# A change to a kernel

A Trainium2 kernel in raw Bass. Each change is traced through the code before it is run; then its result is given, and at the end why.

## The kernel

This version passes the check below. Parts that the changes do not touch are left out, as marked.

~~~python
import concourse.bass as bass
from concourse import mybir
from contextlib import ExitStack
F32 = mybir.dt.float32
BF16 = mybir.dt.bfloat16
ALU = mybir.AluOpType
ACT = mybir.ActivationFunctionType
AX = mybir.AxisListType
P = 128
C = 256
CK = C // P
CH = 512
TT = CH // P
HEADS, KVH, HD = 16, 4, 16
REP = HEADS // KVH
KW = KVH * HD
NE = 8
DI, DS, DTR = 512, 16, 16
# ... lines 19 to 23 left out
class Phase:
# ... lines 25 to 28 left out
    def sb(self, name, shape, dtype=F32):
        return self.ctx.enter_context(self.nc.sbuf_tensor(f"{self.tag}_{name}", shape, dtype))
    def sem(self, name):
        self.sems.append(self.nc.alloc_semaphore(f"{self.tag}_{name}"))
# ... lines 33 to 44 left out
def hold(eng, sem, value, passed):
    eng.wait_ge(sem, value)
    eng.sem_inc(passed, 1)
# ... lines 48 to 51 left out
def make_constants(nc, ident):
    with Phase(nc, "const") as ph:
        made = ph.sem("made")
        with nc.Block() as block:
            @block.gpsimd
            def _(pool):
                nc.gpsimd.memset(ident[:, :], 0.0).then_inc(made, 1)
                pool.wait_ge(made, 1)
                nc.gpsimd.affine_select(out=ident[:, :], in_=ident[:, :], compare_op=ALU.not_equal, fill=1.0,
                                        base=0, pattern=[[-1, P]], channel_multiplier=1).then_inc(made, 1)
                pool.wait_ge(made, 2)
def ffn_in(nc, tag, psum, ident, x, t_out, qp, kp, v_out, w_norm, wqT, wkT, wvT, B, S):
    NC = S // CH
    n_chunks = B * NC
    STORES = 16 * (TT + 3 * (CK + 1))
    with Phase(nc, tag) as ph:
        sb, sem = ph.sb, ph.sem
# ... lines 69 to 93 left out
        with nc.Block() as block:
            @block.sync
            def _(sp):
# ... lines 97 to 101 left out
                def chunk(i, last):
# ... lines 103 to 113 left out
                    for part, done in enumerate((high, mid, low)):
                        sp.wait_ge(done, 2 * (i + 1))
                        for m in range(CK):
                            heads = bass.ds(b * HEADS + m * (P // HD), P // HD)
                            sp.dma_start(qp[heads, part, :, token], q3[:, part, m, :]).then_inc(stored, 16)
# ... lines 119 to 123 left out
            def _(dve):
                def norm(i):
# ... lines 126 to 128 left out
                    hold(dve, stats, 2 * TT * i + TT, dve_passed)
# ... lines 130 to 143 left out
                    for t in range(TT):
                        nc.vector.tensor_scalar(tn[:, t, :], xs[:, t, :], mv[:, t, 0:1], rs[:, 0, t:t + 1],
                                                ALU.subtract, ALU.mult).then_inc(t_ready, 1)
# ... lines 147 to 151 left out
                def split(i):
                    dve.wait_ge(q_ps, i + 1)
                    dve.wait_ge(high, 2 * i + 1)
                    nc.vector.tensor_tensor(qr[:, :, :], psum[:, 2:4, :], q3[:, 0, :, :], ALU.subtract).then_inc(rest, 1)
                    dve.wait_ge(high, 2 * i + 2)
                    nc.vector.tensor_tensor(kr[:, :], psum[0:KW, 4, :], k3[:, 0, :], ALU.subtract).then_inc(rest, 1)
                    dve.wait_ge(stored, STORES * i)
                    dve.wait_ge(mid, 2 * i + 1)
                    nc.vector.tensor_tensor(q3[:, 2, :, :], qr[:, :, :], q3[:, 1, :, :], ALU.subtract).then_inc(low, 1)
                    dve.wait_ge(mid, 2 * i + 2)
                    nc.vector.tensor_tensor(k3[:, 2, :], kr[:, :], k3[:, 1, :], ALU.subtract).then_inc(low, 1)
                norm(0)
                def chunk(i, last):
                    if not last:
                        norm(i + 1)
                    split(i)
                looped(dve, n_chunks, chunk)
            @block.tensor
            def _(pe):
                pe.wait_ge(w_in, 64)
                def chunk(i, last):
                    pe.wait_ge(aT_sb, CK * i)
                    for t in range(TT):
                        pe.wait_ge(a_ready, TT * i + t + 1)
                        for k in range(CK):
                            ins = nc.tensor.transpose(psum[:, k, t * P:(t + 1) * P], an[:, t, k * P:(k + 1) * P],
                                                      ident[:, :])
                    ins.then_inc(aT_ps, 1)
# ... lines 180 to 182 left out
                    for m in range(CK):
                        for k in range(CK):
                            ins = nc.tensor.matmul(psum[:, 2 + m, :], wq[:, k, m * P:(m + 1) * P], aT[:, k, :],
                                                   start=k == 0, stop=k == CK - 1)
                    ins.then_inc(q_ps, 1)
                    for k in range(CK):
                        ins = nc.tensor.matmul(psum[0:KW, 4, :], wk[:, k, :], aT[:, k, :],
                                               start=k == 0, stop=k == CK - 1)
                    ins.then_inc(k_ps, 1)
                    for t in range(TT):
                        for k in range(CK):
                            ins = nc.tensor.matmul(psum[:, 5, t * KW:(t + 1) * KW], aT[:, k, t * P:(t + 1) * P],
                                                   wv[:, k, :], start=k == 0, stop=k == CK - 1)
                    ins.then_inc(v_ps, 1)
                looped(pe, n_chunks, chunk)
            @block.scalar
            def _(act):
# ... lines 200 to 204 left out
                def chunk(i, last):
                    act.wait_ge(aT_ps, i + 1)
                    act.wait_ge(v_ps, i)
                    for k in range(CK):
                        nc.scalar.activation(aT[:, k, :], psum[:, k, :], ACT.Copy, scale=wn[:, k:k + 1]).then_inc(aT_sb, 1)
# ... lines 210 to 213 left out
                    nc.scalar.activation(q3[:, 0, :, :], psum[:, 2:4, :], ACT.Copy).then_inc(high, 1)
                    act.wait_ge(k_ps, i + 1)
                    nc.scalar.activation(k3[:, 0, :], psum[0:KW, 4, :], ACT.Copy).then_inc(high, 1)
                    act.wait_ge(v_ps, i + 1)
                    nc.scalar.activation(vs[:, :, :], psum[:, 5, 0:TT * KW].rearrange("p (t n) -> p t n", n=KW),
                                         ACT.Copy).then_inc(v_ready, 1)
                    act.wait_ge(rest, 2 * i + 1)
                    nc.scalar.activation(q3[:, 1, :, :], qr[:, :, :], ACT.Copy).then_inc(mid, 1)
                    act.wait_ge(rest, 2 * i + 2)
                    nc.scalar.activation(k3[:, 1, :], kr[:, :], ACT.Copy).then_inc(mid, 1)
                root(0)
                looped(act, n_chunks, chunk)
PARTS = 6 * HD
SROWS = PARTS + 3
VW = 32
NEG = -3.0e38
def attention(nc, tag, psum, ident, qp, kp, v_in, ao, B, S):
# ... lines 231 to 237 stand in the diff
    NB = len(blocks)
    pieces = []
    for i in range(NT_Q):
        for c in range(0, i + 1, TT):
            w = min(TT, i + 1 - c) * P
            per = CH // w
            pieces += [(i, c, w, range(h, h + per)) for h in range(0, REP, per)]
    NP = len(pieces)
    PB = 4
    LAG = 2
    E0, PV0 = 1, PB - 1
    def diag(s):
        qb, kb = blocks[s]
# ... lines 251 to 295 stand in the diff
        K = [sb(f"k{p}", [SROWS, S], BF16) for p in range(NBUF)]
        V = [sb(f"v{p}", [P, S // P, VW]) for p in range(NBUF)]
        E = sb("e", [P, PB, REP, CH])
        O = sb("o", [P, CH])
        on = sb("on", [P, TT, REP, HD])
# ... lines 301 to 310 stand in the diff
        sp_passed, pool_passed, pe_passed = sem("sp_passed"), sem("pool_passed"), sem("pe_passed")
        s_ps, e_ready, masked, pv = sem("s_ps"), sem("e_ready"), sem("masked"), sem("pv")
        o_sb, oT_ps, recip, normed, stored = sem("o_sb"), sem("oT_ps"), sem("recip"), sem("normed"), sem("stored")
        BANK_O = 4
        LOADS = 160
        N_MADE = 3 * NBUF + 2
        def phase_steps(eng, step):
            step(0, 0, True)
            with eng.Fori(0, (N - 1) // NBUF) as j:
                for r in range(1, NBUF + 1):
                    step(j * NBUF + r, r % NBUF, False)
        with nc.Block() as block:
            @block.sync
            def _(sp):
                def load(it, par):
                    q, k, v = Q[par], K[par], V[par]
                    row = 0
                    for n in (3, 2, 1):
                        src = qp[bass.ds(it * REP, REP), 0:n, :, :]
                        sp.dma_start(q[row:row + n * HD, :, :], src.rearrange("h p d t -> (p d) h t")).then_inc(loaded[par], 16)
                        for r in range(n):
                            sp.dma_start(k[row + r * HD:row + (r + 1) * HD, :],
                                         kp[bass.ds(it, 1), 3 - n, :, :].rearrange("o d t -> (o d) t")).then_inc(loaded[par], 16)
# ... lines 334 to 343 stand in the diff
                    sp.dma_start(ao[bass.ds(b * S + qb * CH, CH), bass.ds(g * REP * HD, REP * HD)]
                                 .rearrange("(t p) c -> p t c", p=P),
                                 on[:, :, :, :].rearrange("p t h d -> p t (h d)")).then_inc(stored, 16)
# ... lines 347 to 365 stand in the diff
            def _(pool):
                pool.wait_ge(made, N_MADE)
                nc.gpsimd.affine_select(out=mask[:, :], in_=mask[:, :], compare_op=ALU.is_ge, fill=NEG, base=0,
                                        pattern=[[-1, P]], channel_multiplier=1).then_inc(made, 1)
                def step(it, par, first):
                    for s in range(NB):
                        if diag(s) >= 0:
                            off = diag(s) * P
                            hold(pool, e_ready, E0 + 2 * (it * NB + s + 1), pool_passed)
                            part = E[:, s % PB, :, off:off + P]
                            nc.gpsimd.affine_select(out=part, in_=part, compare_op=ALU.is_ge, fill=0.0, base=0,
                                                    pattern=[[0, REP], [1, P]], channel_multiplier=-1).then_inc(masked, 1)
                phase_steps(pool, step)
            @block.tensor
# ... lines 380 to 421 stand in the diff
                    pe.wait_ge(e_ready, E0 + 2 * (it * NB + s + 1))
                    if diag(s) >= 0:
                        n_diag = sum(diag(z) >= 0 for z in range(s + 1))
                        pe.wait_ge(masked, it * NQB * TT + n_diag)
                    if kb == 0:
                        pe.wait_ge(o_sb, it * NQB + qb)
                    for h in range(REP):
                        ins = nc.tensor.matmul(psum[32 * h:32 * h + VW, BANK_O, off:CH], V[par][:, kb, :],
# ... lines 430 to 453 stand in the diff
                            ins = nc.tensor.matmul(psum[:, h, off:CH], k[:, kb * P:(kb + 1) * P],
# ... lines 455 to 502 stand in the diff
                        for hp in range(2):
                            act.wait_ge(s_ps, 2 * (it * NB + s) + hp + 1)
                            if hp == 0:
                                act.wait_ge(pv, PV0 + it * NB + s - PB + 1)
                            nc.scalar.activation(E[:, s % PB, 2 * hp:2 * hp + 2, off:CH], psum[:, 2 * hp:2 * hp + 2, off:CH],
                                                 ACT.Exp, scale=HD ** -0.5).then_inc(e_ready, 1)
                        if s >= LAG and closes(s - LAG):
# ... lines 510 to 519 stand in the diff
                    act.wait_ge(oT_ps, it * NQB + qb)
                    nc.scalar.activation(O[:, :], psum[:, BANK_O, :], ACT.Copy).then_inc(o_sb, 1)
                phase_steps(act, step)
                output(N - 1, NB - 1)
            @block.vector
            def _(dve):
                for p in range(NBUF):
                    nc.vector.memset(V[p][:, :, HD:VW], 0.0).then_inc(made, 1)
                    nc.vector.memset(K[p][PARTS:SROWS, :], 1.0).then_inc(made, 1)
                dve.wait_ge(made, 2 * NBUF)
                for p in range(NBUF):
# ... lines 531 to 558 stand in the diff
                    dve.wait_ge(stored, 16 * (it * NQB + qb))
                    nc.vector.tensor_tensor(on[:, :, :, :], o[:, :, :, 0:HD],
# ... lines 561 to 584 stand in the diff
    ADDED0 = 6
    with Phase(nc, tag) as ph:
        sb, sem = ph.sb, ph.sem
        aos = sb("aos", [P, TT, C])
        ts = sb("ts", [P, TT, C])
        xs = [sb(f"xs{p}", [P, TT, C]) for p in range(2)]
        h = [sb(f"h{p}", [P, TT, C]) for p in range(2)]
        un = sb("un", [P, TT, C])
        aT = sb("aT", [P, CK, CH])
        uT = [sb(f"uT{p}", [P, CK, CH]) for p in range(2)]
# ... lines 595 to 616 left out
        BANK_A, BANK_O, BANK_L, BANKS_E = 0, 2, 2, (4, 5, 6, 7)
# ... lines 618 to 624 left out
        with nc.Block() as block:
            @block.sync
            def _(sp):
                def load(i, par, first=False):
                    if not first:
                        hold(sp, aT_ps, i, sp_passed)
                        hold(sp, h_ready, 2 * i, sp_passed)
                    sp.dma_start(aos[:, :, :], rows(ao, i)).then_inc(at_in, 16)
                    sp.dma_start(ts[:, :, :], rows(t_in, i)).then_inc(at_in, 16)
                    if not first:
# ... lines 635 to 642 left out
                def step(i, par, nxt):
                    if nxt:
# ... lines 645 to 650 left out
            def _(pool):
# ... lines 652 to 657 left out
            def _(pe):
                pe.wait_ge(w_in, 80)
                def project(i):
                    pe.wait_ge(at_in, 32 * (i + 1))
                    pe.wait_ge(uT_sb, CK * i)
                    for t in range(TT):
                        for k in range(CK):
                            ins = nc.tensor.transpose(psum[:, BANK_A + k, t * P:(t + 1) * P],
                                                      aos[:, t, k * P:(k + 1) * P], ident[:, :])
                    ins.then_inc(aT_ps, 1)
                    pe.wait_ge(aT_sb, CK * (i + 1))
                    pe.wait_ge(l_sb, i)
                    for t in range(TT):
                        o = psum[:, BANK_O + t // 2, (t % 2) * C:(t % 2 + 1) * C]
                        for k in range(CK):
                            ins = nc.tensor.matmul(o, aT[:, k, t * P:(t + 1) * P], wo[:, k, :],
                                                   start=k == 0, stop=k == CK - 1)
                        if t % 2:
                            ins.then_inc(o_ps, 1)
                def gate(i, par):
                    for t in range(TT):
                        pe.wait_ge(u_ready, TT * i + t + 1)
                        for k in range(CK):
                            ins = nc.tensor.transpose(psum[:, BANK_A + k, t * P:(t + 1) * P],
                                                      un[:, t, k * P:(k + 1) * P], ident[:, :])
                    ins.then_inc(uT_ps, 1)
                    pe.wait_ge(uT_sb, CK * (i + 1))
                    for t in range(TT):
                        for k in range(CK):
                            ins = nc.tensor.matmul(psum[:, BANK_L, t * NE:(t + 1) * NE], uT[par][:, k, t * P:(t + 1) * P],
                                                   wg[:, k, :], start=k == 0, stop=k == CK - 1)
                    ins.then_inc(l_ps, 1)
                def experts(i, par, tiles):
                    for t in tiles:
                        for e in range(NP):
                            n = t * NP + e
                            pe.wait_ge(added, ADDED0 + TT * NE * i + 2 * (n - 3))
                            for k in range(CK):
                                ins = nc.tensor.matmul(psum[:, BANKS_E[n % 4], :], uT[par][:, k, t * P:(t + 1) * P],
                                                       we[:, k, 2 * e:2 * e + 2, :], start=k == 0, stop=k == CK - 1)
                            ins.then_inc(e_ps, 1)
                project(0)
                gate(0, 0)
                def step(i, par, nxt):
                    if nxt:
                        project(i + 1)
                    experts(i, par, range(0, TT - 1))
                    if nxt:
# ... lines 706 to 709 left out
            def _(act):
                act.wait_ge(w_in, 80)
                def first(i, par):
                    act.wait_ge(aT_ps, i + 1)
                    act.wait_ge(o_ps, 2 * i)
                    for k in range(CK):
                        nc.scalar.activation(aT[:, k, :], psum[:, BANK_A + k, :], ACT.Copy).then_inc(aT_sb, 1)
# ... lines 717 to 726 left out
                    if not (isinstance(i, int) and i < 2):
                        act.wait_ge(e_ps, TT * NP * (i - 1))
                    for k in range(CK):
                        nc.scalar.activation(uT[par][:, k, :], psum[:, BANK_A + k, :], ACT.Copy, scale=wn[:, k:k + 1]).then_inc(uT_sb, 1)
# ... lines 731 to 733 left out
                first(0, 0)
                def step(i, par, nxt):
                    if nxt:
                        first(i + 1, 1 - par)
                phase_steps(act, step)
            @block.vector
            def _(dve):
# ... lines 741 to 743 left out
                def normalise(i, par):
                    for n in range(2):
                        dve.wait_ge(o_ps, 2 * i + n + 1)
                        dve.wait_ge(at_in, 32 * (i + 1))
                        nc.vector.tensor_tensor(h[par][:, 2 * n:2 * n + 2, :],
                                                psum[:, BANK_O + n, :].rearrange("p (t c) -> p t c", t=2),
                                                ts[:, 2 * n:2 * n + 2, :], ALU.add).then_inc(h_ready, 1)
                    dve.wait_ge(squares, TT * (i + 1))
                    nc.vector.tensor_scalar(va[:, :], ss[:, :], 1.0 / C, 1e-6, ALU.mult, ALU.add).then_inc(small, 1)
                    dve.wait_ge(small, i + 1)
                    nc.vector.reciprocal(ri[:, :], va[:, :]).then_inc(inv_var, 1)
                    dve.wait_ge(roots, i + 1)
                    dve.wait_ge(uT_ps, i)
                    for t in range(TT):
                        nc.vector.tensor_scalar(un[:, t, :], h[par][:, t, :], rs[:, t:t + 1], None, ALU.mult).then_inc(u_ready, 1)
                def choose(i, par):
                    done = [0]
                    def did(ins):
                        ins.then_inc(gated, 1)
# ... lines 763 to 770 left out
                    did(nc.vector.reduce_max(best[:, :], lg[:, :, :], AX.X))
                    did(nc.vector.tensor_copy(sel[:, :, :], best[:, :].unsqueeze(2).to_broadcast([P, TT, NE])))
                    did(nc.vector.tensor_tensor(dl[:, :, :], lg[:, :, :], sel[:, :, :], ALU.subtract))
# ... lines 774 to 817 left out
def mamba_in(nc, tag, psum, ident, x, base, xp, zs, w_norm, b_norm, inT, B, S):
    NC = S // CH
    n_chunks = B * NC
    with Phase(nc, tag) as ph:
        sb, sem = ph.sb, ph.sem
# ... lines 823 to 840 left out
        with nc.Block() as block:
            @block.sync
            def _(sp):
# ... lines 844 to 867 left out
            def _(dve):
# ... lines 869 to 907 left out
            def _(pe):
                pe.wait_ge(w_in, 48)
                def chunk(i, last):
                    pe.wait_ge(aT_sb, CK * i)
                    for t in range(TT):
                        pe.wait_ge(a_ready, TT * i + t + 1)
                        for k in range(CK):
                            ins = nc.tensor.transpose(psum[:, k, t * P:(t + 1) * P], an[:, t, k * P:(k + 1) * P],
# ... lines 916 to 918 left out
                    for m in range(DM):
                        for half, bank, read, made in ((0, 2, x_ready, x_ps), (1, 4, z_ready, z_ps)):
                            if not (isinstance(i, int) and i == 0 and m < 2):
                                pe.wait_ge(read, DM * i + m - 1)
                            at = half * DI + m * P
                            for k in range(CK):
                                ins = nc.tensor.matmul(psum[:, bank + m % 2, :], wi[:, k, at:at + P], aT[:, k, :],
# ... lines 926 to 934 left out
            def _(act):
# ... lines 936 to 954 left out
def mamba_scan(nc, tag, psum, ident, reverse, xp, zs, y_other, y_out, conv_w, conv_b, xprojT, dtT, dt_b, a_log, d_w, B, S):
    NC = S // CH
    N = B * NC
    BC = 2 * DS
# ... lines 959 to 961 left out
    BANK_A = 4
# ... lines 963 to 971 left out
        sb, sem = ph.sb, ph.sem
# ... lines 973 to 1021 left out
                def store(i):
                    hold(sp, y_ready, DM * (i + 1), sp_passed)
                    sp.dma_start(cols(y_out, place(i)), yo[:, :, :]).then_inc(stored, 16)
# ... lines 1025 to 1162 left out
                    def split(at):
                        act.wait_ge(xp_ps, i + 1)
                        act.wait_ge(bc_rest, i)
                        nc.scalar.activation(xd[:, :], psum[0:BC + DTR, at, :], ACT.Copy).then_inc(xd_sb, 1)
                        act.wait_ge(xd_sb, i + 1)
                        nc.scalar.activation(bc[par][0:BC, :], xd[0:BC, :], ACT.Copy).then_inc(bc_high, 1)
# ... lines 1169 to 1254 left out
                    def split():
                        dve.wait_ge(bc_high, i + 1)
                        nc.vector.tensor_tensor(rest[:, :], xd[0:BC, :], bc[par][0:BC, :], ALU.subtract).then_inc(bc_rest, 1)
                        dve.wait_ge(bc_rest, i + 1)
                        nc.vector.tensor_copy(mid0[:, :], rest[:, :]).then_inc(made, 1)
# ... lines 1260 to 1326 left out
        sb, sem = ph.sb, ph.sem
# ... lines 1328 to 1331 left out
        w_in, loaded = sem("w_in"), [sem("loaded_even"), sem("loaded_odd")]
# ... lines 1333 to 1378 left out
def macaron_block(nc, x, out, f, m, B, S):
    NT, N = B * S, B * S // CH
# ... lines 1381 to 1391 left out
        psum = ctx.enter_context(nc.psum_tensor("psum", [P, 8, CH], F32))
        ident = ctx.enter_context(nc.sbuf_tensor("ident", [P, P], F32))
# ... lines 1394 to 1405 left out
def kernel(**inputs):
# ... lines 1407 to 1410 left out
    B, S, _ = a["L0_attn_x"].shape
    turned = lambda w: np.ascontiguousarray(np.swapaxes(w, -1, -2))
# ... lines 1413 to 1437 left out
~~~

## The check

Each version is built for the chip and then run in the instruction-level simulator with its race detector on. The run must end, and the outputs must be finite and agree with the reference within bounds. A version can fail by a data race, a semaphore race, a deadlock, NaN or inf, wrong values, a read of memory that it has not written, or a refusal by the build. The simulator fills memory that was never written with NaN and refuses most reads of bytes that still belong to an earlier tile. The race detector takes semaphore waits and drains, with what follows from them, as order. Queue order serves between TensorE's matmuls and transposes, except in the row-tile case below; on another engine it does not order a compute instruction's write after an earlier compute instruction's read, whatever the distance. It also counts as data races, when nothing orders them, two engines on one PSUM bank and 32-partition quadrant, reads included; two matmuls from different row tiles of one tiling mode into one bank and quadrant; and two Pool instructions in which different Q7 cores both read or both write the same 16 partitions, the cores being counted from each operand's start partition. A wait on an engine's compute instruction covers its earlier compute instructions. Most reads of SBUF or PSUM bytes last written under another tensor's name are refused, padding included.

## Change 1, to the kernel above

~~~diff
--- before.py
+++ after.py
@@ -231,7 +231,6 @@
     NT_Q = S // P
     NQB = S // CH
     N = B * KVH
-    MROWS = REP * NT_Q
     NBUF = 3
     assert N > 1 and (N - 1) % NBUF == 0
     blocks = [(qb, kb) for qb in range(NQB) for kb in range(TT * (qb + 1))]
@@ -251,45 +250,72 @@
         return kb - TT * qb
     def closes(s):
         return s >= 0 and blocks[s][1] == TT * (blocks[s][0] + 1) - 1
-    M_END = NB - 5 if NB >= 10 else 1
-    M_TURN = M_END
-    M_MID = M_TURN + 1
-    span = [CH - max(diag(s), 0) * P + 64 for s in range(NB)]
-    cost = [w * len(heads) + 90 for _, _, w, heads in pieces]
-    before = [0]
-    for s in range(NB):
-        due = sum(cost) * sum(span[:s + 1]) / sum(span[:M_END])
-        n = before[-1]
-        while n < NP and sum(cost[:n + 1]) <= due + 1:
-            n += 1
-        before.append(n)
-    assert before[M_END] == NP
-    share = [pieces[before[s]:before[s + 1]] for s in range(NB)]
-    uses = []
-    for s in range(NB):
-        uses += [("piece", n) for n in range(before[s], before[s + 1])]
+    HALF = NT_Q // 2
+    MR = REP * HALF
+    NP0 = sum(i < HALF for i, _, _, _ in pieces)
+    s_half = next(s for s in range(NB) if blocks[s][0] == NQB // 2)
+    D = max(1, s_half - 4)
+    width = [CH - max(diag(s), 0) * P for s in range(NB)]
+    def back_close(s):
         back = s - LAG - 1
         if back >= 0 and closes(back):
-            uses += [("out", blocks[back][0])]
-        elif back < 0 and closes(NB + back):
-            uses += [("out", NQB - 1)]
-        uses += [("max", 0)] * (s == M_TURN)
-    uses += [("gap", 0)] * (-len(uses) % 3)
-    place = {use: n for n, use in enumerate(uses)}
-    turn_bank = lambda use: 5 + place[use] % 3
+            return blocks[back][0]
+        if back < 0 and closes(NB + back):
+            return NQB - 1
+        return None
+    def spread(todo, steps, beside):
+        work = [w * len(heads) + 64 for _, _, w, heads in (pieces[n] for n in todo)]
+        room = [7 * width[s] + 400 for s in steps]
+        total, got, cum, out = sum(work) + sum(beside[s] for s in steps), 0, 0, []
+        used = 0
+        for k, s in enumerate(steps):
+            used += beside[s]
+            due = total * sum(room[:k + 1]) / sum(room)
+            n = got
+            while n < len(todo) and used + work[n] <= due + 1:
+                used += work[n]
+                n += 1
+            if s == steps[-1]:
+                n = len(todo)
+            out.append(todo[got:n])
+            got = n
+        return out
+    beside = [900 * (back_close(s) is not None) for s in range(NB)]
+    steps = list(range(NB))
+    turned = [0]
+    for s in steps:
+        turned.append(turned[-1] + 7 * width[s] + 400)
+    PUTS = 16 * 3 * REP
+    T = NP - NP * turned[D] // turned[NB]
+    assert NP0 < T < NP
+    head = spread(list(range(T)), steps[D:], beside)
+    tails = {False: spread(list(range(T, NP)), steps[:D], beside), True: spread(list(range(NP0, NP)), steps[:D], beside)}
+    F0 = D + next(k for k, todo in enumerate(head) if NP0 - 1 in todo)
+    TURN1, TURN0 = D, max(F0, D) + 1
+    assert TURN0 + 1 < NB
+    def share(first, s):
+        return [("tail", n) for n in tails[first][s]] if s < D else [("head", n) for n in head[s - D]]
+    U = {}
+    for first in (False, True):
+        uses = []
+        for s in range(NB):
+            uses += share(first, s)
+            qb = back_close(s)
+            if qb is not None and not (first and s <= LAG):
+                uses += [("out", qb)]
+            uses += [("max", 1)] * (s == TURN1) + [("max", 0)] * (s == TURN0)
+        U[first] = [("gap", 0)] * (-len(uses) % 3) + uses
+    place = {first: {use: n for n, use in enumerate(U[first])} for first in U}
+    turn_bank = lambda first, use: 5 + place[first][use] % 3
     def out_of(it, qb):
         return it - 1 if qb == NQB - 1 else it
-    def used_before(it, use):
-        n = place[use] - 3
-        for _ in range(len(uses)):
-            at, kind = (it, uses[n]) if n >= 0 else (it - 1, uses[n + len(uses)])
-            early = isinstance(it, int) and ((kind[0] == "out" and out_of(at, kind[1]) < 0) or at < -1 or (at == -1 and kind[0] == "out"))
-            if kind[0] != "gap" and not early:
-                return at, kind
-            n -= 3
-            if n < -len(uses):
-                return None
-        return None
+    def used_before(first, it, use):
+        n = place[first][use] - 3
+        if n >= 0 and U[first][n][0] != "gap":
+            return it, U[first][n]
+        if first:
+            return None
+        return it - 1, U[False][-3:][place[first][use] % 3]
     with Phase(nc, tag) as ph:
         sb, sem = ph.sb, ph.sem
         Q = [sb(f"q{p}", [SROWS, REP, S], BF16) for p in range(NBUF)]
@@ -301,10 +327,10 @@
         rec = sb("rec", [P, TT, REP])
         mask = sb("mask", [P, P], BF16)
         identb = sb("identb", [P, P], BF16)
-        mx = sb("mx", [P, REP, NT_Q, NQB])
-        nm = sb("nm", [P, MROWS])
-        m3 = sb("m3", [MROWS, 3, P], BF16)
-        mr = sb("mr", [MROWS, P])
+        mx = sb("mx", [P, REP, 2, HALF, NQB])
+        nm = sb("nm", [P, REP, HALF])
+        m3 = sb("m3", [MR, 3, P], BF16)
+        mr = sb("mr", [MR, P])
         made, loaded = sem("made"), [sem(f"loaded{p}") for p in range(NBUF)]
         m_ps, m_red, n_max, mT_ps = sem("m_ps"), sem("m_red"), sem("n_max"), sem("mT_ps")
         m_high, m_rest, m_mid, m_low, m_in = sem("m_high"), sem("m_rest"), sem("m_mid"), sem("m_low"), sem("m_in")
@@ -334,10 +360,12 @@
                         row += n * HD
                     sp.dma_start(v[:, :, 0:HD], v_in[bass.ds(it, 1), :, :].rearrange("o (n p) d -> p (o n) d", p=P)
                                  ).then_inc(loaded[par], 16)
-                def put_maxima(it, par):
+                def put_maxima(it, par, g):
                     for p_ in range(3):
-                        sp.wait_ge((m_high, m_mid, m_low)[p_], it + 1)
-                        sp.dma_start(Q[par][PARTS + p_:PARTS + p_ + 1, :, :], m3[:, p_, :]).then_inc(m_in, 16)
+                        sp.wait_ge((m_high, m_mid, m_low)[p_], 2 * it + g + 1)
+                        for h in range(REP):
+                            sp.dma_start(Q[par][PARTS + p_:PARTS + p_ + 1, h, g * HALF * P:(g + 1) * HALF * P],
+                                         m3[h * HALF:(h + 1) * HALF, p_, :]).then_inc(m_in, 16)
                 def store(it, qb):
                     b, g = it // KVH, it % KVH
                     sp.wait_ge(normed, it * NQB + qb + 1)
@@ -347,19 +375,24 @@
                 sp.wait_ge(made, N_MADE + 1)
                 for it in range(NBUF - 1):
                     load(it, it)
-                put_maxima(0, 0)
+                put_maxima(0, 0, 0)
                 def step(it, par, first):
                     if not first:
                         store(it - 1, NQB - 1)
                         hold(sp, pv, PV0 + it * NB, sp_passed)
                     load((it + 2) % N, (par + 2) % NBUF)
-                    for qb in range(NQB - 1):
-                        store(it, qb)
-                    put_maxima(it + 1, (par + 1) % NBUF)
+                    for s in range(NB):
+                        if s == TURN1 + 1:
+                            put_maxima(it, par, 1)
+                        if s == TURN0 + 1:
+                            put_maxima(it + 1, (par + 1) % NBUF, 0)
+                        qb = back_close(s)
+                        if qb is not None and qb < NQB - 1:
+                            store(it, qb)
                 phase_steps(sp, step)
                 store(N - 1, NQB - 1)
                 sp.wait_ge(stored, 16 * NQB * N)
-                sp.wait_ge(m_in, 48 * (N + 1))
+                sp.wait_ge(m_in, PUTS * (2 * N + 1))
                 for p in range(NBUF):
                     sp.wait_ge(loaded[p], LOADS * len(range(p, N + 2, NBUF)))
             @block.gpsimd
@@ -380,42 +413,41 @@
             def _(pe):
                 pe.sem_inc(pv, PV0)
                 pe.wait_ge(made, N_MADE + 1)
-                def bank_is_free(it, use):
-                    found = used_before(it, use)
+                def bank_is_free(first, it, use):
+                    found = used_before(first, it, use)
                     if found is None:
                         return
                     at, (kind, n) = found
-                    if kind == "piece":
+                    if kind == "tail":
+                        pe.wait_ge(m_red, at * NP + n + 1)
+                    elif kind == "head":
                         pe.wait_ge(m_red, (at + 1) * NP + n + 1)
                     elif kind == "out":
                         pe.wait_ge(normed, out_of(at, n) * NQB + n + 1)
                     elif kind == "max":
-                        pe.wait_ge(m_high, at + 2)
-                        pe.wait_ge(m_rest, at + 2)
-                def maxima(it, par, first, todo, beside=True):
+                        pe.wait_ge(m_high, 2 * (at + 1 - n) + n + 1)
+                        pe.wait_ge(m_rest, 2 * (at + 1 - n) + n + 1)
+                def maximum(par, n, turn):
                     q, k = Q[par], K[par]
-                    if first == 0 and todo:
-                        pe.wait_ge(loaded[par], LOADS * (it // NBUF + 1))
-                    for n, (i, c, w, heads) in enumerate(todo, first):
-                        turn = turn_bank(("piece", n))
-                        if beside:
-                            bank_is_free(it - 1, ("piece", n))
-                        else:
-                            same = [j for j in range(n) if turn_bank(("piece", j)) == turn]
-                            if same:
-                                pe.wait_ge(m_red, same[-1] + 1)
-                        for j, h in enumerate(heads):
-                            at = psum[:, turn, j * w:(j + 1) * w]
-                            is_diag = c + TT > i
-                            ins = nc.tensor.matmul(at, q[0:PARTS, h, i * P:(i + 1) * P], k[0:PARTS, c * P:c * P + w],
-                                                   start=True, stop=not is_diag)
-                            if is_diag:
-                                ins = nc.tensor.matmul(psum[:, turn, (j + 1) * w - P:(j + 1) * w], identb[:, :], mask[:, :],
-                                                       start=False, stop=True)
-                        ins.then_inc(m_ps, 1)
-                def turn_maxima(it):
-                    hold(pe, n_max, it + 1, pe_passed)
-                    nc.tensor.transpose(psum[0:MROWS, turn_bank(("max", 0)), 0:P], nm[:, :], ident[:, :]).then_inc(mT_ps, 1)
+                    i, c, w, heads = pieces[n]
+                    for j, h in enumerate(heads):
+                        at = psum[:, turn, j * w:(j + 1) * w]
+                        is_diag = c + TT > i
+                        ins = nc.tensor.matmul(at, q[0:PARTS, h, i * P:(i + 1) * P], k[0:PARTS, c * P:c * P + w],
+                                               start=True, stop=not is_diag)
+                        if is_diag:
+                            ins = nc.tensor.matmul(psum[:, turn, (j + 1) * w - P:(j + 1) * w], identb[:, :], mask[:, :],
+                                                   start=False, stop=True)
+                    ins.then_inc(m_ps, 1)
+                def maxima(first, it, par, todo):
+                    for kind, n in todo:
+                        if (kind, n) == ("head", 0):
+                            pe.wait_ge(loaded[(par + 1) % NBUF], LOADS * ((it + 1) // NBUF + 1))
+                        bank_is_free(first, it, (kind, n))
+                        maximum(par if kind == "tail" else (par + 1) % NBUF, n, turn_bank(first, (kind, n)))
+                def turn_maxima(it, g, turn):
+                    hold(pe, n_max, 2 * it + g + 1, pe_passed)
+                    nc.tensor.transpose(psum[0:MR, turn, 0:P], nm[:, :, :].rearrange("p h i -> p (h i)"), ident[:, :]).then_inc(mT_ps, 1)
                 def weighted(it, par, s):
                     qb, kb = blocks[s]
                     off = max(diag(s), 0) * P
@@ -430,24 +462,29 @@
                                                E[:, s % PB, h, off:CH], start=kb == 0, stop=closes(s),
                                                tile_position=(0, 32 * h))
                     ins.then_inc(pv, 1)
-                def turn_output(it, qb, at):
+                def turn_output(it, qb, turn):
                     pe.wait_ge(o_sb, it * NQB + qb + 1)
-                    if at is not None:
-                        bank_is_free(at, ("out", qb))
-                    for t in range(TT):
-                        ins = nc.tensor.transpose(psum[:, turn_bank(("out", qb)), t * P:(t + 1) * P], O[:, t * P:(t + 1) * P], ident[:, :])
+                    for t in range(TT):
+                        ins = nc.tensor.transpose(psum[:, turn, t * P:(t + 1) * P], O[:, t * P:(t + 1) * P], ident[:, :])
                     ins.then_inc(oT_ps, 1)
-                for s in range(NB):
-                    maxima(0, 0, before[s], share[s], beside=False)
-                turn_maxima(0)
+                pe.wait_ge(loaded[0], LOADS)
+                for n in range(NP0):
+                    if n >= 3:
+                        pe.wait_ge(m_red, n - 2)
+                    maximum(0, n, 5 + n % 3)
+                turn_maxima(0, 0, 5)
+                pe.wait_ge(m_high, 1)
+                pe.wait_ge(m_rest, 1)
                 def step(it, par, first):
                     q, k = Q[par], K[par]
-                    nxt = (par + 1) % NBUF
                     last = (par + 2) % NBUF
-                    pe.wait_ge(m_in, 48 * (it + 1))
                     for s in range(NB):
                         qb, kb = blocks[s]
                         off = max(diag(s), 0) * P
+                        if s == 0:
+                            pe.wait_ge(m_in, PUTS * (2 * it + 1))
+                        if s == s_half:
+                            pe.wait_ge(m_in, PUTS * (2 * it + 2))
                         def score(h):
                             if h % 2 == 0:
                                 pe.wait_ge(e_ready, E0 + 2 * (it * NB + s) + h // 2 - 1)
@@ -455,48 +492,51 @@
                                                    q[:, h, qb * CH + off:(qb + 1) * CH], start=True, stop=True)
                             if h % 2:
                                 ins.then_inc(s_ps, 1)
-                        cut = [before[s] + len(share[s]) * n // 4 for n in range(5)]
+                        todo = share(first, s)
+                        cut = [len(todo) * n // 4 for n in range(5)]
                         def some_maxima(n):
-                            maxima(it + 1, nxt, cut[n], pieces[cut[n]:cut[n + 1]])
+                            maxima(first, it, par, todo[cut[n]:cut[n + 1]])
                         score(0)
                         score(1)
                         some_maxima(0)
                         score(2)
+                        some_maxima(1)
                         score(3)
-                        some_maxima(1)
                         some_maxima(2)
                         if s >= LAG:
                             weighted(it, par, s - LAG)
                         elif not first:
                             weighted(it - 1, last, NB + s - LAG)
                         some_maxima(3)
-                        back = s - LAG - 1
-                        if back >= 0 and closes(back):
-                            turn_output(it, blocks[back][0], it)
-                        elif back < 0 and closes(NB + back) and not first:
-                            turn_output(it - 1, NQB - 1, it)
-                        if s == M_TURN:
-                            bank_is_free(it, ("max", 0))
-                            turn_maxima(it + 1)
+                        out = back_close(s)
+                        if out is not None and not (first and s <= LAG):
+                            bank_is_free(first, it, ("out", out))
+                            turn_output(out_of(it, out), out, turn_bank(first, ("out", out)))
+                        if s == TURN1:
+                            bank_is_free(first, it, ("max", 1))
+                            turn_maxima(it, 1, turn_bank(first, ("max", 1)))
+                        if s == TURN0:
+                            bank_is_free(first, it, ("max", 0))
+                            turn_maxima(it + 1, 0, turn_bank(first, ("max", 0)))
                 phase_steps(pe, step)
                 for s in range(NB - LAG, NB):
                     weighted(N - 1, (N - 1) % NBUF, s)
-                pe.wait_ge(m_red, (N + 1) * NP)
-                pe.wait_ge(m_rest, N + 1)
+                pe.wait_ge(m_red, N * NP + T)
+                pe.wait_ge(m_rest, 2 * N + 1)
                 pe.wait_ge(normed, N * NQB - 1)
-                turn_output(N - 1, NQB - 1, None)
+                turn_output(N - 1, NQB - 1, 5)
             @block.scalar
             def _(act):
-                def split_high(it):
-                    act.wait_ge(mT_ps, it + 1)
-                    act.wait_ge(m_in, 48 * it)
-                    nc.scalar.activation(m3[:, 0, :], psum[0:MROWS, turn_bank(("max", 0)), 0:P], ACT.Copy).then_inc(m_high, 1)
-                def split_middle(it):
-                    act.wait_ge(m_rest, it + 1)
+                def split_high(it, g, turn):
+                    act.wait_ge(mT_ps, 2 * it + g + 1)
+                    act.wait_ge(m_in, PUTS * (2 * it + g))
+                    nc.scalar.activation(m3[:, 0, :], psum[0:MR, turn, 0:P], ACT.Copy).then_inc(m_high, 1)
+                def split_middle(it, g):
+                    act.wait_ge(m_rest, 2 * it + g + 1)
                     nc.scalar.activation(m3[:, 1, :], mr[:, :], ACT.Copy).then_inc(m_mid, 1)
                 act.sem_inc(e_ready, E0)
-                split_high(0)
-                split_middle(0)
+                split_high(0, 0, 5)
+                split_middle(0, 0)
                 def step(it, par, first):
                     for s in range(NB):
                         off = max(diag(s), 0) * P
@@ -510,10 +550,14 @@
                             output(it, s - LAG)
                         elif s < LAG and closes(NB + s - LAG) and not first:
                             output(it - 1, NB + s - LAG)
-                        if s == M_TURN:
-                            split_high(it + 1)
-                        if s == M_MID:
-                            split_middle(it + 1)
+                        if s == TURN1:
+                            split_high(it, 1, turn_bank(first, ("max", 1)))
+                        if s == TURN1 + 1:
+                            split_middle(it, 1)
+                        if s == TURN0:
+                            split_high(it + 1, 0, turn_bank(first, ("max", 0)))
+                        if s == TURN0 + 1:
+                            split_middle(it + 1, 0)
                 def output(it, s):
                     qb = blocks[s][0]
                     act.wait_ge(pv, PV0 + it * NB + s + 1)
@@ -531,28 +575,29 @@
                     nc.vector.memset(V[p][:, :, HD:HD + 1], 1.0).then_inc(made, 1)
                 nc.vector.memset(mask[:, :], 0.0).then_inc(made, 1)
                 nc.vector.tensor_copy(identb[:, :], ident[:, :]).then_inc(made, 1)
-                nc.vector.memset(mx[:, :, :, :], NEG).then_inc(recip, 1)
-                def reduce(it, first, todo):
-                    for n, (i, c, w, heads) in enumerate(todo, first):
-                        dve.wait_ge(m_ps, it * NP + n + 1)
-                        if n == 0:
-                            dve.wait_ge(n_max, it)
-                        nc.vector.reduce_max(mx[:, heads[0]:heads[-1] + 1, i, c // TT],
-                                             psum[:, turn_bank(("piece", n)), 0:len(heads) * w].rearrange("p (h w) -> p h w", w=w),
-                                             AX.X).then_inc(m_red, 1)
-                def negate(it):
-                    dve.wait_ge(m_red, (it + 1) * NP)
-                    dve.wait_ge(mT_ps, it)
-                    nc.vector.tensor_reduce(nm[:, :], mx[:, :, :, :].rearrange("p h i c -> p (h i) c"), AX.X, ALU.max,
-                                            negate=True).then_inc(n_max, 1)
-                def split(it):
-                    dve.wait_ge(m_high, it + 1)
-                    nc.vector.tensor_tensor(mr[:, :], psum[0:MROWS, turn_bank(("max", 0)), 0:P], m3[:, 0, :], ALU.subtract).then_inc(m_rest, 1)
-                    dve.wait_ge(m_mid, it + 1)
+                nc.vector.memset(mx[:, :, :, :, :], NEG).then_inc(recip, 1)
+                def reduce(it, n, turn):
+                    i, c, w, heads = pieces[n]
+                    dve.wait_ge(m_ps, it * NP + n + 1)
+                    if n == 0 and not (isinstance(it, int) and it == 0):
+                        dve.wait_ge(n_max, 2 * it - 1)
+                    if n == NP0:
+                        dve.wait_ge(n_max, 2 * it)
+                    nc.vector.reduce_max(mx[:, heads[0]:heads[-1] + 1, i // HALF, i % HALF, c // TT],
+                                         psum[:, turn, 0:len(heads) * w].rearrange("p (h w) -> p h w", w=w),
+                                         AX.X).then_inc(m_red, 1)
+                def negate(it, g):
+                    dve.wait_ge(m_red, it * NP + (NP if g else NP0))
+                    dve.wait_ge(mT_ps, 2 * it + g)
+                    nc.vector.tensor_reduce(nm[:, :, :], mx[:, :, g, :, :], AX.X, ALU.max, negate=True).then_inc(n_max, 1)
+                def split(it, g, turn):
+                    dve.wait_ge(m_high, 2 * it + g + 1)
+                    nc.vector.tensor_tensor(mr[:, :], psum[0:MR, turn, 0:P], m3[:, 0, :], ALU.subtract).then_inc(m_rest, 1)
+                    dve.wait_ge(m_mid, 2 * it + g + 1)
                     nc.vector.tensor_tensor(m3[:, 2, :], mr[:, :], m3[:, 1, :], ALU.subtract).then_inc(m_low, 1)
-                def normalise(it, qb):
+                def normalise(it, qb, turn):
                     dve.wait_ge(oT_ps, it * NQB + qb + 1)
-                    o = psum[:, turn_bank(("out", qb)), :].rearrange("p (t h d) -> p t h d", t=TT, h=REP)
+                    o = psum[:, turn, :].rearrange("p (t h d) -> p t h d", t=TT, h=REP)
                     dve.wait_ge(normed, it * NQB + qb)
                     nc.vector.reciprocal(rec[:, :, :], o[:, :, :, HD]).then_inc(recip, 1)
                     dve.wait_ge(recip, it * NQB + qb + 2)
@@ -561,24 +606,27 @@
                                             rec[:, :, :].unsqueeze(3).to_broadcast([P, TT, REP, HD]), ALU.mult
                                             ).then_inc(normed, 1)
                 dve.wait_ge(recip, 1)
-                for s in range(NB):
-                    reduce(0, before[s], share[s])
-                negate(0)
-                split(0)
+                for n in range(NP0):
+                    reduce(0, n, 5 + n % 3)
+                negate(0, 0)
+                split(0, 0, 5)
                 def step(it, par, first):
                     for s in range(NB):
-                        reduce(it + 1, before[s], share[s])
-                        back = s - LAG - 1
-                        if back >= 0 and closes(back):
-                            normalise(it, blocks[back][0])
-                        elif back < 0 and closes(NB + back) and not first:
-                            normalise(it - 1, NQB - 1)
-                        if s == M_END - 1:
-                            negate(it + 1)
-                        if s == M_MID:
-                            split(it + 1)
+                        for kind, n in share(first, s):
+                            reduce(it if kind == "tail" else it + 1, n, turn_bank(first, (kind, n)))
+                        out = back_close(s)
+                        if out is not None and not (first and s <= LAG):
+                            normalise(out_of(it, out), out, turn_bank(first, ("out", out)))
+                        if s == D - 1:
+                            negate(it, 1)
+                        if s == F0:
+                            negate(it + 1, 0)
+                        if s == TURN1 + 1:
+                            split(it, 1, turn_bank(first, ("max", 1)))
+                        if s == TURN0 + 1:
+                            split(it + 1, 0, turn_bank(first, ("max", 0)))
                 phase_steps(dve, step)
-                normalise(N - 1, NQB - 1)
+                normalise(N - 1, NQB - 1, 5)
 def ffn_out(nc, tag, psum, ident, ao, t_in, x, x_out, w_norm, woT, gateT, expT, n_chunks):
     NP = NE // 2
     GATE = 13
~~~

### Trace

**Step 1. Hunks in order.**
- Head: `MROWS`, `M_END`, `M_TURN`, `M_MID` go. `HALF`, `MR`, `NP0`, `D`, `T`, `F0`, `TURN1`, `TURN0`, `share`, `U`, `place`, `used_before` come. PSUM banks 5 to 7 rotate by `place % 3`.
- Tiles: `mx`, `nm`, `m3`, `mr` are reshaped to halves.
- sync: `put_maxima` runs per half and head; `m_in` now counts `PUTS` = 192.
- tensor: `bank_is_free`, `maximum`, `maxima`, `turn_maxima`, `turn_output`, a new prologue, and waits at `s == 0` and `s == s_half`.
- scalar: `split_high` and `split_middle` twice per step.
- vector: `reduce`, `negate`, `split`, `normalise` with new counts and places.

**Step 2. Tiles and operands.** `mx[:, :, g, :, :]` is [P, REP, HALF, NQB], reduced on X into `nm` [P, REP, HALF]. `nm` is contiguous, so its view transposes into `psum[0:MR, ...]`, with MR = 4·HALF. Rows h·HALF to (h+1)·HALF of `m3` hold head h. `put_maxima` sends them to HALF·P columns of one Q row, so element counts agree. `mx` is filled by the memset, and `dve.wait_ge(recip, 1)` orders it.

**Step 3. Counts.** `negate(it, g)` is `n_max` number 2it+g+1. `reduce` at n = 0 waits for 2it−1, which is `negate(it-1, 0)`. At n = NP0 it waits for 2it, which is `negate(it-1, 1)`. The second write of each half of `mx` therefore follows its read. `negate(it, g)` waits `mT_ps` at 2it+g, so the previous transpose has finished reading `nm`. `m_red` for tails of `it` and heads of `it+1` runs on without a gap: T..NP−1, then 0..T−1. In `bank_is_free`, "max" gives 2it+2 for n = 1 and 2(it+1)+1 for n = 0, which are the right split numbers.

**Step 4. Does the ring join between steps?** Gaps stand in front, so each list length is a multiple of 3 and its last three uses lie in banks 5, 6, 7. A use at place 0 to 2 looks back to `U[False][-3:][place % 3]`, the right bank. For the first step `used_before` returns None, and `pe.wait_ge(m_high, 1)` with `pe.wait_ge(m_rest, 1)` covers the prologue, since the vector engine's split comes after its reductions. This join is consistent.

**Step 5. Can a bank wait of TensorE depend on a VectorE instruction that stands behind work TensorE has not issued?** The vector step issues every reduction of `share(first, s)`, then `normalise`, then the negates, and only then
`if s == TURN1 + 1: split(...)` and `if s == TURN0 + 1: split(...)`.
The max use is the last use of its step in `U`. The third use after it has the same bank. Its TensorE wait is `pe.wait_ge(m_rest, ...)`, incremented by that split. So three or more uses in step TURN1+1 or TURN0+1 would close a cycle. The sequence length S comes from the shape of `L0_attn_x`, which is unseen, so sizes are tried by hand.

**Step 6. S = 1024 (NQB 2, NB 12).** Per tile i the pieces number 1, 2, 4, 4, 5, 6, 8, 8, so NP = 38 and NP0 = 11. `s_half` = 4, so D = 1. The `turned` total is 37056 and `turned[1]` is 3984, so T = 38 − 4 = 34. Head work is 30·576 + the 448-sized ones: pieces 3 to 6 and the four of i = 6 weigh 448. The first figure needs correcting: 26·576 + 8·448 = 18560. `beside` adds 900 at s = 2 and s = 6, giving 20360 over a room of 33072.
- s=1: due 1901, pieces 0–2. s=2: due 3250, piece 3 and out(1). Only two uses follow max(1), so TURN1 survives.
- s=3: due 4048, pieces 4, 5. s=4: due 6501, pieces 6–9.
- s=5: due 8953, pieces 10–13. Piece NP0−1 = 10 is here, so F0 = 5 and TURN0 = 6.
- s=6: due 11406 with 900 used, pieces 14–16, then out(0), max(0).
- s=7: due 13859, with 11080 used: pieces 17, 18, 19, 20.

If max(0) is at place p, head 19 is at p+3 with the same bank. `used_before` returns (it, ("max", 0)). TensorE waits for `m_rest` ≥ 2(it+1)+1 before piece 19. For it = 0 that is 3. `m_rest` has reached 1 from the prologue and 2 from `split(0, 1)`. The third comes from `split(1, 0)` at s = 7, behind `reduce(1, 19)`. That reduction waits `dve.wait_ge(m_ps, NP + 20)`, incremented only when TensorE issues piece 19. Neither can go on.

**Step 7. S = 2048 (NQB 4, NB 40).** NP = 140 and `s_half` = 12, so D = 8. `turned[8]` = 26496 of 137856, so T = 140 − 26 = 114. Head work is 114·576 − 12·128 = 64128, plus 1800, giving 65928 over 111360. At s = 8 due is 2358: pieces 0–3 (2176 used). At s = 9 due is 4186: pieces 4, 5, 6 and 7 (4096). Step TURN1+1 = 9 holds four uses. Head 6 has the bank of max(1), so TensorE waits `m_rest` ≥ 2 in the very first step. `split(0, 1)` stands behind `reduce(1, 6)`, which waits for that piece. The same cycle closes.

**Step 8. S = 512 (NQB 1).** Here `s_half` = 0, so TensorE at s = 0 waits for `m_in` of `PUTS * 2`. The second half's puts need tails, which TensorE issues only later in that same step. The attention phase, taken alone, also hangs at this size.

**Step 9. Does another path increment `m_rest` or spare the wait?** Its printed increment is only in `split`. `bank_is_free` runs before every head piece, and `some_maxima` issues all pieces of s before s+1. ScalarE's `split_high` at TURN0 can deliver `m_high`, but that does not satisfy `m_rest`. No path out remains.

**Step 10. Remaining places.** `put_maxima(it, par, 1)` writes Q rows from PARTS on, while `maximum` reads rows 0:PARTS, and score reads of the second half wait on `m_in` at `s_half`. `m3` rewrites wait `m_in` at `PUTS * (2 * it + g)`. The final `turn_output` on bank 5 waits `m_red` at N·NP + T, `m_rest` at 2N+1, and `normed`. These close.

**Step 11. Weighing.** Counts, shapes and the ring join hold. The fault is the order on VectorE: the split that frees the max bank comes after reductions of pieces needing that bank. It is certain on every schedule, since both queues issue in order, and it hits S = 1024 and 2048 as worked; at S = 512 the attention phase, taken alone, hangs through `s_half`. S itself is unseen, which leaves some doubt. The forecast is a hang during the attention phase, with TensorE on `m_rest` and VectorE on `m_ps`.

Verdict before the run: it deadlocks (chance of passing: 4 in 100).

### Result

The version deadlocked.

~~~text
DeadlockException: Deadlock detected!
simulate(): machine quiescent with 53 timeline(s) still parked — deadlock:
  core 0 I-1099: parked on SemWait { wait: SyncWait { sync_type: semaphore, id: 117, ant_name: Some("ffn1_att_e_ready"), wait_mode: sem_ge_imm, wait_value: Some(23), wait_reg: None }, receive_overhead_ns: 8 }
  core 0 I-2092: parked on SemWait { wait: SyncWait { sync_type: semaphore, id: 109, ant_name: Some("ffn1_att_m_rest"), wait_mode: sem_ge_imm, wait_value: Some(2), wait_reg: None }, receive_overhead_ns: 29 }
  core 0 I-608: parked on SemWait { wait: SyncWait { sync_type: semaphore, id: 110, ant_name: Some("ffn1_att_m_mid"), wait_mode: 
~~~

## Trying a fix

Steps 5 and 7 found it. `m_rest` ≥ 2 is `split(0, 1)`, behind VectorE's reductions of step 9; e_ready 23 is likely Pool's `hold` for s = 10. Only the `m_rest` subtraction must precede them, at both turns; waiting there for `m_mid` adds dependence. The message is cut.

~~~diff
--- before.py
+++ after.py
@@ -594,4 +594,5 @@
                     dve.wait_ge(m_high, 2 * it + g + 1)
                     nc.vector.tensor_tensor(mr[:, :], psum[0:MR, turn, 0:P], m3[:, 0, :], ALU.subtract).then_inc(m_rest, 1)
+                def finish(it, g):
                     dve.wait_ge(m_mid, 2 * it + g + 1)
                     nc.vector.tensor_tensor(m3[:, 2, :], mr[:, :], m3[:, 1, :], ALU.subtract).then_inc(m_low, 1)
@@ -611,4 +612,5 @@
                 negate(0, 0)
                 split(0, 0, 5)
+                finish(0, 0)
                 def step(it, par, first):
                     for s in range(NB):
@@ -623,6 +625,10 @@
                             negate(it + 1, 0)
                         if s == TURN1 + 1:
+                            finish(it, 1)
+                        if s == TURN0 + 1:
+                            finish(it + 1, 0)
+                        if s == TURN1:
                             split(it, 1, turn_bank(first, ("max", 1)))
-                        if s == TURN0 + 1:
+                        if s == TURN0:
                             split(it + 1, 0, turn_bank(first, ("max", 0)))
                 phase_steps(dve, step)
~~~

`split` now waits only for `m_high` at the end of its turn step, which needs nothing that TensorE issues later, so `m_rest` arrives before the bank is wanted. `finish` keeps its old step, and stands before the next `split`, whose wait for `m_high` follows ScalarE's wait for `m_in` and, through sync's puts, the `m_low` of `finish`, so `mr` is read before it is rewritten even if TURN0 equals TURN1 + 1. Counts do not change. The remaining risk is a second fault in parts of the long rewrite that the hang kept from running, such as later steps or values. Chance of passing: 84 in 100.

The patched version passed the check.

The run bears out that moving the `m_rest` subtraction ahead of the next step's reductions is enough; the version was not run on a chip. The patch cures the fault and keeps the change whole. It gives up one step's slack before VectorE waits for `m_high`. Keeping pieces out of the two steps after the turns would also do, at the price of their spreading. Neither turn's move was tested alone.

## Why change 1 failed

The rule comes from the code: on an in-order queue, the instruction that releases a bank must not stand behind work whose input needs that bank.

Before the change no pieces fell in steps from `M_END` on, and `split` ran at `M_MID`, so no reduction of its own step stood ahead of it.

A chip would hang as well: the Trainium skill's page on TensorE gives VectorE a strict FIFO, and the same waits stand there (not run).

The trace in hindsight. The forecast before the run was right. Steps 5 and 7 are the deciding ones and hold when recounted: NP = 140, D = 8, T = 114, due 2358 and 4186, four uses at s = 9.

The sequence length was the open doubt, since it comes from the shape of `L0_attn_x`, which is unseen. The parked `m_rest` at 2 together with `e_ready` at 23 fits S = 2048, whereas Step 6's S = 1024 case would stop at 3. Steps 6 and 8 treat sizes that were likely not run. The waits that Step 10 goes through are unchanged in the patched version, which passed with them.

To carry over. When work that rotates through shared PSUM banks is spread over more steps, check for each bank wait that the instruction releasing the bank stands on its own queue ahead of every instruction that needs the waiter's next output. Count the uses between the two.
